# A change to a kernel

A Trainium2 kernel in raw Bass. Each change is traced through the code before it is run; then its result is given, and at the end why.

## The inputs

From the reference program:

~~~python
kernel_name = 'mk_adaln_attn_ffn_d1_seqx_r8_5a3939'
~~~

The reference program's inputs, by name, type and shape:

~~~text
x: float32 [32, 32, 512]
itok_B_0_30: int32 [32]
itok_B_0_7: int32 [32]
L0_cond_weights: float32 [32, 32, 32]
L0_attn_wq: float32 [512, 512]
L0_attn_wk: float32 [512, 512]
L0_attn_wv: float32 [512, 512]
L0_attn_wo: float32 [512, 512]
L0_cond2_W: float32 [512, 512]
L0_cond2_Wr: float32 [8, 512]
L0_cond2_A: float32 [8, 16, 512]
L0_cond2_B: float32 [8, 512, 16]
L0_ffn_up: float32 [16, 32, 128]
L0_ffn_down: float32 [16, 128, 32]
L0_ffn_perm: int32 [512]
~~~

## The kernel

This version passes the check below. Parts that the changes do not touch are left out, as marked.

~~~python
from contextlib import ExitStack
import numpy as np
import concourse.bass as bass
from concourse import mybir
F32 = mybir.dt.float32
F32R = mybir.dt.float32r
I32 = mybir.dt.int32
U32 = mybir.dt.uint32
BF16 = mybir.dt.bfloat16
ALU = mybir.AluOpType
ACT = mybir.ActivationFunctionType
AX_X = mybir.AxisListType.X
P = 128
B, T, D = 32, 32, 512
# ... lines 15 to 18 left out
KC = D // P
TILES = B * T // P
BT = P // T
GT = 2
G = TILES // GT
# ... lines 24 to 30 left out
for _name, _n in [("ident", P), ("cos", T), ("sin", T), ("causal", T), ("head", HG), ("pair", 2),
                  ("pos", 1), ("expert", E), ("pick", E), ("tie", E * E)]:
# ... lines 33 to 35 left out
def constants():
# ... lines 37 to 41 left out
    pos = np.arange(T, dtype=np.float32)
    theta = (np.float32(1.0) / np.float32(10000.0) ** (np.arange(0, HD, 2, dtype=np.float32) / np.float32(HD)))
    angle = np.outer(pos, theta.astype(np.float32)).astype(np.float32)
# ... lines 45 to 50 left out
    put("pos", (p % T)[:, None])
# ... lines 52 to 55 left out
def build(nc, x, xT, who, wcond, wq, wk, wv, wo, w2b, wr, wa, up, down, perm, consts, cols, rows, out):
    ctx = ExitStack()
    with ctx:
# ... lines 59 to 62 left out
        WT = {n: sb(f"{n}T", [P, 2, KC, D], F32R) for n in ("wq", "wk", "wv", "wo", "w2")}
# ... lines 64 to 96 left out
        raw = {"wq": rows_of(pbd0), "wk": rows_of(act0), "wv": rows_of(act1), "wo": rows_of(act0)}
# ... lines 98 to 106 left out
        unperm, y2 = WT["wq"][:, 0, :, :], xc
# ... lines 108 to 132 left out
        unused = cut(G)
# ... lines 134 to 137 left out
        def con(name):
            return cst[:, _AT[name][0]:_AT[name][1]]
        ident = con("ident")
        BANKS = {"A": 2, "S": 2, "F": 4}
# ... lines 142 to 145 left out
        def A(g, k):
            return "A", 8 * g + k
        def S_at(g):
            return 8 * g - 2 if g else 0
        def S_scores(g, i):
            if g == G - 1:
                return ("A", 8 * G + i) if i < 2 else ("S", S_at(g) + i - 2)
            return "S", S_at(g) + i
        def PVi(g, t):
            if g == G - 1:
                return "A", 8 * G + 2 + t
            return "S", S_at(g) + 4 + (2 if g else 1) * t
        def S_down(g, h):
            if g + 1 < G - 1:
                return "S", S_at(g + 1) + 5 + 2 * h
            return "S", S_at(G - 1) + 2 * (g - (G - 2)) + 2 + h
        F_AT = {}
        def f_fill(*names):
            for name in names:
                F_AT[name] = len(F_AT)
        f_fill(("w2", 0), ("w2", 1), ("w2", 2), ("b", 0), ("w2", 3))
        def f_ffn(g):
            f_fill((g, "LR"), (g, "LH"), (g, "W", 0), (g, "LT"))
            if g + 1 < G:
                f_fill((g, "W", 1))
            f_fill((g, "GTR"))
            f_fill(*((g, "UP", r, j) for r in range(2) for j in range(4)))
# ... lines 173 to 187 stand in the diff
            return Fi(name, k)
        def wait_rope(eng, g, i):
            if (g, i) == (0, 3):
                eng.wait_ge(roped_v, 1)
            else:
                eng.wait_ge(roped, ropes_to(g, i))
# ... lines 194 to 196 left out
        COND, Q, K_, V = 0, 2, 4, 6
# ... lines 198 to 208 left out
        def wait_full(eng, item):
            r, n = item
            eng.wait_ge(full[r][n % BANKS[r]], n // BANKS[r] + 1)
        def wait_read(eng, item):
            r, n = item
            eng.wait_ge(free[r][n % BANKS[r]], n // BANKS[r] + 1)
        W_AT = {"wq": 0, "wk": 2, "wv": 4, "wo": 6, "a": 8}
        def wait_w(eng, name, n=2):
            if name == "wo":
                eng.wait_ge(wo_lo, n)
            else:
                eng.wait_ge(w_lo, W_AT[name] + n - (2 if name == "a" else 0))
        def wait_scored(eng, n):
            tile, c = n // KC, n % KC
            if c == KC - 1:
                wait_full(eng, S_scores(tile // GT, 2 * (tile % GT) + 1))
# ... lines 225 to 238 left out
        d_w = {n: sem(f"d_{n}") for n in ("wq", "wk", "wv", "wo", "w2b", "a", "r")}
# ... lines 240 to 243 left out
        d_up, d_dn, d_wgs, d_wg = sem("d_up"), sem("d_dn"), sem("d_wgs"), [sem(f"d_wg{t}") for t in range(GT)]
        w_hi, w_lo, wo_lo = sem("w_hi"), sem("w_lo"), sem("wo_lo")
# ... lines 246 to 270 left out
        w_d = {"wq": wq, "wk": wk, "wv": wv, "wo": wo}
        block = ctx.enter_context(nc.Block())
        @block.sync
        def _(sp):
            def load_x(g):
                sp.dma_start(xs[:, g % XS, :, :], x_d[g]).then_inc(d_x[g], 16)
            def load_xt(g):
                sp.dma_start(xt[:, g % 2, :, :], xT[g]).then_inc(d_xt[g], 16)
            def load_w(name):
                sp.dma_start(raw[name], w_d[name].rearrange("(c p) k -> p c k", p=P)).then_inc(d_w[name], 16)
            sp.dma_start(cst[:, :], consts).then_inc(d_cst, 16)
            wq_rows = wq.rearrange("(c p) k -> p c k", p=P)
            load_x(0)
            sp.dma_start(raw["wq"][:, 0:2, :], wq_rows[:, 0:2, :]).then_inc(d_w["wq"], 16)
            sp.wait_ge(d_wg[0], 16)
# ... lines 286 to 298 stand in the diff
            sp.dma_start(upw[:, :, :], up).then_inc(d_up, 16)
            sp.dma_start(dn[:, :, :], down).then_inc(d_dn, 16)
            sp.dma_start(rT[:, :, :], wr.rearrange("(c p) k -> p c k", p=P)).then_inc(d_w["r"], 16)
            for r in range(2):
                wait_full(sp, A(0, COND + r))
            load_x(2)
            load_xt(0)
            wait_full(sp, prep("w2", KC - 1))
            load_xt(1)
            for r in range(2):
                wait_full(sp, A(1, COND + r))
            load_x(3)
            for r in range(2):
                wait_full(sp, A(2, COND + r))
# ... lines 313 to 319 stand in the diff
                    sp.wait_ge(x1_low, 2 * g + 2)
                    wait_full(sp, Fi(g, "LR"))
# ... lines 322 to 328 stand in the diff
        @block.gpsimd
        def _(pool):
# ... lines 331 to 342 left out
            def perm_rows():
                for c in range(KC):
                    pool.indirect_dma_start(out=raw_w2b[c], out_offset=None, in_=w2b,
                                            in_offset=bass.IndirectOffsetOnAxis(
                                                ap=permc[:, c:c + 1].bitcast(U32), axis=0)
                                            ).then_inc(d_w["w2b"], 16)
            def rope(g, i):
# ... lines 350 to 352 left out
                pool.tensor_tensor(rv, rv, con("sin").unsqueeze(1).to_broadcast([P, 2 * N // T, T]),
                                   ALU.mult).then_inc(rot_sin, 1)
                pool.wait_ge(rot_sin, ropes_to(g, i))
                wait_read(pool, A(g, (Q, K_)[i // 2] + i % 2))
                pool.tensor_tensor(dst, dst, rv, ALU.add).then_inc(roped, 1)
            def k_blocks(g, t, c):
                n = 8 * g + 4 * t + c
                wait_rope(pool, g, 2 + c // 2)
                if g == 0 and t == 1:
                    wait_full(pool, prep("w2", KC - 1))
                if g:
                    wait_scored(pool, n - GT * KC)
                kv = kr[:, c, P * t:P * t + P].rearrange("p (b s) -> p b s", b=BT)
                pool.tensor_tensor(
                    kbd[:, t, c, :, :].rearrange("p b (h s) -> p b h s", h=HG),
                    kv.unsqueeze(2).to_broadcast([P, BT, HG, T]),
                    con("head").unsqueeze(1).unsqueeze(3).to_broadcast([P, BT, HG, T]),
                    ALU.mult).then_inc(kbd_p, 1)
            def kbd_zeros(t):
                wait_full(pool, S_scores(G - 1, 2 * t + 1))
                pool.memset(kbd[:, t, :, :, :], 0.0).then_inc(kbd_zero, 1)
            def wo_los():
                for h in range(2):
                    rows = slice(2 * h, 2 * h + 2)
                    pool.wait_ge(w_hi, W_AT["wo"] + h + 1)
                    pool.tensor_tensor(WT["wo"][:, 1, rows, :], raw["wo"][:, rows, :],
                                       WT["wo"][:, 0, rows, :].bitcast(F32), ALU.subtract).then_inc(wo_lo, 1)
            def add_rows(g, *cs):
                if cs[0] == 0:
                    pool.wait_ge(rows_ready, G - 1)
                    pool.wait_ge(d_x1[g], 16)
                for c in cs:
                    wait_read(pool, S_down(g, c // 2))
# ... lines 386 to 412 left out
            pool.wait_ge(d_w["wk"], 16)
# ... lines 414 to 416 left out
            for t in range(GT):
                for c in range(2):
                    k_blocks(0, t, c)
            wait_w(pool, "wq")
            pool.memset(pbd[:, 0, :, :, :], 0.0).then_inc(pbd_zero, 1)
            for g in range(G):
                more = g + 1 < G
                if more:
# ... lines 425 to 428 left out
                if more:
# ... lines 430 to 432 left out
                if more:
                    for i in range(1, 4):
                        rope(g + 1, i)
                    for t in range(GT):
                        k_blocks(g + 1, t, 1)
                        k_blocks(g + 1, t, 3)
# ... lines 439 to 451 left out
                elif g and more:
                    add_rows(g - 1, 0, 1, 2, 3)
        @block.tensor
        def _(pe):
# ... lines 456 to 459 left out
            def prep_w2(k):
                it = prep("w2", k)
# ... lines 462 to 465 left out
            def prep_b():
                it = prep("b")
# ... lines 468 to 471 left out
            def cond(g, t):
                pe.wait_ge(d_x[g], 16)
                pe.wait_ge(wbd_ready, g + 2 if g else t + 1)
                its = [A(g, COND + r) for r in range(2)]
                if t == 0:
                    for it in its:
                        wait_free(pe, it)
                for c in range(KC):
                    for r, it in enumerate(its):
# ... lines 481 to 486 left out
            def qk(g, name, first, i):
                W = WT[name]
                if name == "wq" and i == 0:
                    for r in range(2):
                        wait_read(pe, A(g, COND + r))
                it = A(g, first + i)
                wait_free(pe, it)
                for k in range(KC):
                    if g == 0 and i == 0 and k % 2 == 0:
                        wait_w(pe, name, k // 2 + 1)
                    for h in range(2):
                        c = 2 * i + h
                        last = mm3(bank(it)[:, N * h:N * h + N],
                                   W[:, 0, k, P * c:P * c + P], W[:, 1, k, P * c:P * c + P],
                                   xc[:, 0, k, :], xc[:, 1, k, :], h == 0 and k == 0, h == 1 and k == KC - 1,
                                   skip=True)
                last.then_inc(s_full(it), 1)
            def v(g, t):
                it = A(g, V + t)
# ... lines 506 to 515 stand in the diff
                for it in its:
                    wait_free(pe, it)
                for r, it in enumerate(its):
                    rows = slice(P // 2 * r, P // 2 * r + T)
# ... lines 520 to 527 stand in the diff
                        for r in range(2):
                            rows = slice(P // 2 * r, P // 2 * r + P // 2)
                            last = pe.matmul(bank(its[r])[T * b:T * b + T, P * c:P * c + P],
                                             qr[rows, c, at:at + T], kbd[rows, t, c, b, :], start=False, stop=True,
                                             skip_group_check=True)
                            if c == KC - 1 and b == BT - 1:
                                last.then_inc(s_full(its[r]), 1)
                    if c < KC - 1:
                        last.then_inc(scored, 1)
            def pv(g, t, c):
                it = PVi(g, t)
                if c == 0:
                    wait_free(pe, it)
                    wait_read(pe, A(g, V + t))
# ... lines 542 to 547 left out
                for e in range(2):
                    for j in range(4):
                        last = pe.matmul(bank(it)[32 * j:32 * j + 32, P * c:P * c + P],
                                         vz_of(g, t)[:, 4 * c + j, HD * e:HD * e + 2 * HD],
                                         pbd_of(g, t, c // 2)[:, HC * (c % 2) + 2 * j + e, :, :],
# ... lines 553 to 559 stand in the diff
                W, o = WT["wo"], attn
                for h in range(2):
                    c = 2 * i + h
                    for k in range(KC):
                        last = mm3(bank(it)[:, N * h:N * h + N],
                                   W[:, 0, k, P * c:P * c + P], W[:, 1, k, P * c:P * c + P],
                                   o[:, 0, k, :], o[:, 1, k, :], k == 0, k == KC - 1)
                last.then_inc(s_full(it), 1)
            def router(g):
# ... lines 569 to 575 stand in the diff
                last.then_inc(s_full(it), 1)
            def lora_down(g, i):
                it = Fi(g, "LH")
                if i == 0:
                    wait_free(pe, it)
                pe.wait_ge(x1_low, 2 * g + i + 1)
                for k in (2 * i, 2 * i + 1):
                    last = mm3(bank(it)[:, 0:N], aT[:, 0, k, :], aT[:, 1, k, :],
                               x1[:, 0, k, :], x1[:, 1, k, :], k == 0, k == KC - 1)
                if i == 1:
                    last.then_inc(s_full(it), 1)
            def turn_logits(g):
                it = Fi(g, "LT")
                wait_free(pe, it)
                wait_read(pe, Fi(g, "LR"))
                for t in range(GT):
                    last = pe.matmul(bank(it)[:, E * t:E * t + E], lg[:, P * t:P * t + P], con("pick"),
                                     start=True, stop=True)
                last.then_inc(s_full(it), 1)
            def turn_gates(g):
                it = Fi(g, "GTR")
                wait_free(pe, it)
                pe.wait_ge(gex_ready, g + 1)
                for t in range(GT):
                    last = pe.transpose(bank(it)[:, P * t:P * t + P],
                                        gex[:, t, :, :].rearrange("p e r -> p (e r)"), ident)
                last.then_inc(s_full(it), 1)
            def experts_base(g, c, ks=range(KC)):
                it = Wi(g, c // 2)
                if c % 2 == 0 and ks[0] == 0:
                    wait_free(pe, it)
                W, h = WT["w2"], c % 2
                for k in ks:
                    mm3(bank(it)[:, N * h:N * h + N], W[:, 0, k, P * c:P * c + P], W[:, 1, k, P * c:P * c + P],
                        x1[:, 0, k, :], x1[:, 1, k, :], h == 0 and k == 0, False, skip=True)
            def experts_lora(g, i):
                it = Wi(g, i)
                pe.wait_ge(hg_ready, g + 1)
                for h in range(2):
                    c = 2 * i + h
                    last = mm3(bank(it)[:, N * h:N * h + N], bT[:, 0, P * c:P * c + P], bT[:, 1, P * c:P * c + P],
                               hg[:, 0, :], hg[:, 1, :], False, h == 1, skip=True)
                last.then_inc(s_full(it), 1)
            def ffn_up(g, r):
                wait_read(pe, Wi(g, r))
                for c in (2 * r, 2 * r + 1):
                    for j in range(4):
                        it = Fi(g, "UP", r, j)
                        if c % 2 == 0:
                            wait_free(pe, it)
                        at = slice(FD * j, FD * j + FD)
                        last = pe.matmul(bank(it)[:, N * (c % 2):N * (c % 2) + N], upw[at, c, :], x2[at, c, :],
                                         start=True, stop=True)
                        if c % 2:
                            last.then_inc(s_full(it), 1)
            def ffn_down(g, c):
                alone = g == G - 1 and c // 2 == 1
                it = Y_chunk(c) if alone else S_down(g, c // 2)
                at = 0 if alone else N * (c % 2)
                if at == 0:
                    wait_free(pe, it)
                for j in range(4):
                    if c % 2 == 0:
                        wait_read(pe, Fi(g, "UP", c // 2, j))
                for j in range(4):
                    last = pe.matmul(bank(it)[32 * j:32 * j + 32, at:at + N],
                                     dn[:, 4 * c + j, :], act[:, c // 2, j, c % 2, :],
                                     start=True, stop=True)
# ... lines 644 to 650 stand in the diff
                    o = 2 * i + h
                    ins = pe.matmul(bank(it)[:, N * h:N * h + N], unperm[:, c, P * o:P * o + P], y2[:, part, c, :],
                                    start=first and h == 0, stop=last and h == 1, skip_group_check=True)
                if last:
                    ins.then_inc(s_full(it), 1)
            def idle_products(n):
# ... lines 657 to 666 stand in the diff
            qk(0, "wk", K_, 1)
            pe.wait_ge(d_w["w2b"], 16 * KC)
# ... lines 669 to 788 stand in the diff
                unpermute(0, 0, i, first=True)
                unpermute(1, 0, i)
            wait_read(pe, S_down(G - 1, 0))
# ... lines 792 to 797 stand in the diff
                pe.wait_ge(y_hi, 3)
                unpermute(3, 0, i)
# ... lines 800 to 804 left out
        def _(sc):
            def copy(dst, src):
                return sc.activation(dst, src, ACT.Copy)
            def w_his(name, src, dst, landed, halves=(0, 1)):
                for h, got in enumerate(landed):
                    if h not in halves:
                        continue
                    if got is not None:
                        sc.wait_ge(got, 16)
                    rows = slice(KC // len(landed) * h, KC // len(landed) * h + KC // len(landed))
                    copy(dst[:, 0, rows, :], src[:, rows, :]).then_inc(w_hi, 1)
            def blocks(g):
                sc.wait_ge(d_wgs, 16)
                for r in range(2):
                    wait_full(sc, A(g - 1, COND + r))
                for b in range(2):
                    i = sc.activation(wbd[:, :, b, :], wg[:, GT * g:GT * g + GT, :], ACT.Copy,
                                      scale=con("pair")[:, b:b + 1])
                i.then_inc(wbd_ready, 1)
            def turned_hi(it, dst):
                wait_full(sc, it)
                copy(dst, bank(it)[:, :]).then_inc(prep_hi, 1)
            def cond_hi(g, r):
                it = A(g, COND + r)
                wait_full(sc, it)
                sc.activation(half_of(0, r), by_half(it), ACT.Copy).then_inc(xc_hi, 1)
            def v_out(g, t):
                it = A(g, V + t)
                if g == 0 and t == 0:
                    sc.wait_ge(vz_zero, 1)
                if GT * g + t >= 3:
                    wait_full(sc, PVi(*divmod(GT * g + t - 3, GT)))
                wait_full(sc, it)
                dst = vz_of(g, t).rearrange("p q (s f) -> p q s f", f=HD)[:, :, 0:3:2, :]
                copy(dst, bank(it)[:, :].rearrange("p (q s f) -> p q s f", s=2, f=HD)).then_inc(s_free(it), 1)
            def exp(g, i):
                wait_read(sc, S_scores(g, i))
                sc.activation(pr[:, i, :, :], pr[:, i, :, :], ACT.Exp, scale=float(HD) ** -0.5
                              ).then_inc(exped, 1)
# ... lines 844 to 849 stand in the diff
                it = Fi(g, "LH")
                wait_full(sc, it)
                copy(hs, bank(it)[:, 0:N]).then_inc(s_free(it), 1)
            def probs_block(g, t, i):
                n = 4 * g + 2 * t + i
                sc.wait_ge(turned, n + 1)
                if n >= 2:
                    wait_pv(sc, 2 * (n - 2) + 1)
                else:
                    sc.wait_ge(pbd_zero, 2)
                for b in range(BT):
                    at = slice(T * b, T * b + T)
                    last = copy(pbd_of(g, t, i)[at, :, b, :], pT(2 * t + i)[at, :, :])
                last.then_inc(pbd_a, 1)
            def split_hi(it, dst, s):
                wait_full(sc, it)
                copy(dst, bank(it)[:, :].rearrange("p (c n) -> p c n", n=dst.shape[-1])).then_inc(s, 1)
            def gelu(g, r):
                for j in range(4):
                    it = Fi(g, "UP", r, j)
                    wait_full(sc, it)
                    if g and j == 0:
                        wait_full(sc, S_down(g - 1, r))
                    sc.activation(act[:, r, j, :, :], bank(it)[:, :].rearrange("p (h n) -> p h n", h=2), ACT.Gelu
                                  ).then_inc(s_free(it), 1)
            def x2_out(g, i):
                it = Wi(g, i)
                wait_full(sc, it)
                copy(x2[:, 2 * i:2 * i + 2, :], bank(it)[:, :].rearrange("p (c n) -> p c n", n=N)
                     ).then_inc(s_free(it), 1)
            def y_out(g, i):
                it = S_down(g, i)
                wait_full(sc, it)
                if g:
                    sc.wait_ge(d_out[g - 1], 16 * KC)
# ... lines 885 to 891 stand in the diff
                wait_full(sc, it)
                copy(y2[:, 0, c, :], bank(it)[:, 0:N]).then_inc(y_hi, 1)
            def o_out(g, t):
                if g + 1 < G:
# ... lines 896 to 902 stand in the diff
            w_his("wq", raw["wq"], WT["wq"], (d_w["wq"], d_wq2), (0,))
            cond_hi(0, 0)
            cond_hi(0, 1)
            w_his("wq", raw["wq"], WT["wq"], (d_w["wq"], d_wq2), (1,))
            w_his("wk", raw["wk"], WT["wk"], (d_w["wk"], None))
            w_his("wv", raw["wv"], WT["wv"], (d_w["wv"], None))
            blocks(1)
            for k in range(KC - 1):
                turned_hi(prep("w2", k), WT["w2"][:, 0, k, :])
            turned_hi(prep("b"), bT[:, 0, :])
            w_his("wo", raw["wo"], WT["wo"], (d_w["wo"], None))
            v_out(0, 0)
            turned_hi(prep("w2", KC - 1), WT["w2"][:, 0, KC - 1, :])
# ... lines 916 to 920 left out
            w_his("a", raw_a, aT, (d_w["a"],))
            for g in range(G):
                more = g + 1 < G
                if g == 0:
                    probs_block(0, 0, 0)
                    probs_block(0, 0, 1)
                    exp(0, 2)
                    exp(0, 3)
                    probs_block(0, 1, 0)
                    v_out(1, 0)
                    o_out(0, 0)
                    probs_block(0, 1, 1)
                    v_out(1, 1)
# ... lines 934 to 955 stand in the diff
                    probs_block(g, 0, 0)
                    h_out(g - 1)
                    gate_exp(g - 1)
                    probs_block(g, 0, 1)
                    exp(g, 2)
                    exp(g, 3)
                    gelu_table(g - 1)
                    o_out(g, 0)
# ... lines 964 to 990 stand in the diff
        def _(ve):
            steps = [0]
# ... lines 993 to 1003 left out
            def w_los(name, src, dst, n, halves=(0, 1)):
                for h in halves[:n]:
                    rows = slice(KC // n * h, KC // n * h + KC // n)
                    ve.wait_ge(w_hi, W_AT[name] + h + 1)
                    ve.tensor_tensor(dst[:, 1, rows, :], src[:, rows, :], dst[:, 0, rows, :].bitcast(F32),
                                     ALU.subtract).then_inc(w_lo, 1)
            def w2_los(*ks):
                for k in ks:
                    split_lo(prep("w2", k), WT["w2"][:, 0, k, :], WT["w2"][:, 1, k, :], prep_hi,
                             k + 1 if k < KC - 1 else KC + 1)
            def cond_lo(g, r):
                it = A(g, COND + r)
                ve.wait_ge(xc_hi, GT * g + r + 1)
                wait_full(ve, it)
                ve.tensor_tensor(half_of(1, r), by_half(it), half_of(0, r).bitcast(F32), ALU.subtract
                                 ).then_inc(s_free(it), 1)
            def first_blocks(t):
                ve.wait_ge(d_wg[t], 16)
                for b in range(2):
                    i = ve.tensor_scalar(wbd[:, t, b, :], wg[:, t, :], con("pair")[:, b:b + 1], None, ALU.mult)
                i.then_inc(wbd_ready, 1)
            def blocks(g):
                ve.wait_ge(d_wgs, 16)
                for r in range(2):
                    wait_full(ve, A(g - 1, COND + r))
                for b in range(2):
                    i = ve.tensor_scalar(wbd[:, :, b, :], wg[:, GT * g:GT * g + GT, :],
                                         con("pair")[:, b:b + 1], None, ALU.mult)
                i.then_inc(wbd_ready, 1)
            def rope(g, i):
                n = 4 * g + i
                it = A(g, (Q, K_)[i // 2] + i % 2)
# ... lines 1036 to 1046 left out
                ve.tensor_tensor(dst, src.rearrange("p (c d) -> p c d", d=T),
                                 con("cos").unsqueeze(1).to_broadcast([P, 2 * N // T, T]), ALU.mult
                                 ).then_inc(s_free(it), 1)
                if (g, i) == (0, 3):
                    rv = rot_of(g, i).rearrange("p c (b d) -> p (c b) d", d=T)
                    ve.wait_ge(rot_v, 1)
                    ve.tensor_tensor(rv, rv, con("sin").unsqueeze(1).to_broadcast([P, 2 * N // T, T]),
# ... lines 1054 to 1057 left out
            def k_blocks(g, t, c):
                n = 8 * g + 4 * t + c
                wait_rope(ve, g, 2 + c // 2)
                if g == 0 and t == 1:
                    wait_full(ve, prep("w2", KC - 1))
                if g:
                    wait_scored(ve, n - GT * KC)
                kv = kr[:, c, P * t:P * t + P].rearrange("p (b s) -> p b s", b=BT)
                ve.tensor_tensor(
                    kbd[:, t, c, :, :].rearrange("p b (h s) -> p b h s", h=HG),
                    kv.unsqueeze(2).to_broadcast([P, BT, HG, T]),
                    con("head").unsqueeze(1).unsqueeze(3).to_broadcast([P, BT, HG, T]),
                    ALU.mult).then_inc(kbd_v, 1)
            def max_shift(g, i):
                it = S_scores(g, i)
# ... lines 1073 to 1079 left out
            def sums(g, i):
                n = 4 * g + i
                ve.wait_ge(exped, n + 1)
                ve.tensor_reduce(sm[:, i, :], pr[:, i, :, :], AX_X, ALU.add).then_inc(summed, 1)
                ve.wait_ge(summed, n + 1)
                ve.reciprocal(mx[:, i, :], sm[:, i, :]).then_inc(recip, 1)
# ... lines 1086 to 1096 left out
                last.then_inc(pbd_v, 1)
            def o_lo(g, t):
                at = slice(P * t, P * t + P)
# ... lines 1100 to 1106 stand in the diff
                ve.tensor_tensor(half, bank(it)[:, :].rearrange("p (c n) -> p c n", n=N), half, ALU.add
                                 ).then_inc(s_free(it), 1)
            def x1_lo(g, i):
# ... lines 1110 to 1113 left out
            def unpermuter():
                wait_full(ve, A(G - 1, Q + 1))
# ... lines 1116 to 1119 left out
            def y_lo_half():
                split_lo(S_down(G - 1, 0), y2[:, 0, 0:2, :], y2[:, 1, 0:2, :], y_hi, 1)
# ... lines 1122 to 1127 left out
            def x2_second():
                it = Wi(G - 1, 1)
                wait_full(ve, it)
# ... lines 1131 to 1137 stand in the diff
                                 ).then_inc(s_free(it), 1)
            def logits_out(g):
                it = Fi(g, "LR")
                wait_full(ve, it)
                ve.tensor_copy(lg, bank(it)[:, 0:N]).then_inc(s_free(it), 1)
# ... lines 1143 to 1147 left out
            def gates_top(g):
                it = Fi(g, "LT")
# ... lines 1150 to 1161 left out
                tie = con("tie").rearrange("p (e f) -> p e f", e=E).unsqueeze(1).to_broadcast(pairs)
# ... lines 1163 to 1173 left out
            def gate_h(g):
                it = Fi(g, "GTR")
                wait_full(ve, it)
                wait_read(ve, Fi(g, "LH"))
# ... lines 1178 to 1184 left out
            ve.tensor_scalar(idx[:, :], ids[:, 0, :], float(T), con("pos"), ALU.mult, ALU.add).then_inc(idx_ready, 1)
            step(ve.tensor_copy(langf, ids[:, 1, :]))
            step(ve.tensor_tensor(bias, con("expert").unsqueeze(1).to_broadcast([P, TILES, E]),
                                  langf.unsqueeze(2).to_broadcast([P, TILES, E]), ALU.is_equal))
            step(ve.tensor_scalar(bias, bias, LANG_BIAS, None, ALU.mult))
            ve.tensor_copy(mask_b[:, :], con("causal")).then_inc(mask_ready, 1)
            for r in range(2):
                rows = slice(P // 2 * r, P // 2 * r + T)
                ve.tensor_copy(ident_b[rows, :, :], con("ident")[rows, rows].unsqueeze(1).to_broadcast([T, BT, T])
                               ).then_inc(mask_ready, 1)
            ve.wait_ge(d_permc, 16)
            step(ve.tensor_copy(permf, permc[:, :]))
# ... lines 1197 to 1233 stand in the diff
                    gates_out(g - 1)
                    max_shift(g, 3)
                    gate_h(g - 1)
                    sums(g, 2)
                    sums(g, 3)
                    turn(g, 2)
                    probs_half(0)
                    turn(g, 3)
                    probs_half(1)
# ... lines 1243 to 1251 stand in the diff
                    turn(g, 0)
                    turn(g, 1)
                    gate_h(g - 1)
                    rope(g + 1, 0)
                    sums(g, 2)
                    sums(g, 3)
# ... lines 1258 to 1264 left out
                    k_blocks(g + 1, 0, 0)
                    k_blocks(g + 1, 0, 2)
                    o_lo(g, 0)
                    k_blocks(g + 1, 1, 0)
                    k_blocks(g + 1, 1, 2)
                    o_lo(g, 1)
                else:
                    w2_los(2)
                    max_shift(0, 2)
                    max_shift(0, 3)
                    split_lo(prep("b"), bT[:, 0, :], bT[:, 1, :], prep_hi, KC)
                    rope(1, 0)
                    sums(0, 2)
                    sums(0, 3)
                    w2_los(3)
# ... lines 1280 to 1286 left out
                    k_blocks(1, 0, 0)
                    k_blocks(1, 0, 2)
                    o_lo(0, 1)
                    k_blocks(1, 1, 0)
                    k_blocks(1, 1, 2)
                if more:
                    max_shift(g + 1, 0)
                    max_shift(g + 1, 1)
                if g == 0:
                    w_los("a", raw_a, aT, 1)
                add_x(g, 0)
                if more:
                    sums(g + 1, 0)
                x1_lo(g, 0)
                if g + 2 == G:
                    sums(G - 1, 1)
                add_x(g, 1)
                if g + 2 < G:
# ... lines 1305 to 1315 stand in the diff
            unpermuter()
            x2_second()
# ... lines 1318 to 1363 left out
~~~

## The check

Each version is built for the chip and then run in the instruction-level simulator with its race detector on. The run must end, and the outputs must be finite and agree with the reference within bounds. A version can fail by a data race, a semaphore race, a deadlock, NaN or inf, wrong values, a read of memory that it has not written, or a refusal by the build. The simulator fills memory that was never written with NaN and refuses most reads of bytes that still belong to an earlier tile.

## Change 1, to the kernel above

~~~diff
--- before.py
+++ after.py
@@ -173,15 +173,20 @@
         for _g in range(G):
             if _g:
                 f_ffn(_g - 1)
-            f_fill((_g, "WO", 0), (_g, "WO", 1))
+            if _g + 1 < G:
+                f_fill((_g, "WO", 0), (_g, "WO", 1))
         f_ffn(G - 1)
-        f_fill((G - 1, "UN", 0), (G - 1, "UN", 1))
+        f_fill((G - 1, "UN", 1))
         def Fi(*name):
             return "F", F_AT[name]
         def Wi(g, i):
-            return ("A", 8 * G + 4) if (g, i) == (G - 1, 1) else Fi(g, "W", i)
+            return ("A", 8 * G + 6) if (g, i) == (G - 1, 1) else Fi(g, "W", i)
+        def WOi(g, i):
+            return ("A", 8 * G + 4 + i) if g == G - 1 else Fi(g, "WO", i)
         def Y_chunk(c):
-            return ("A", 8 * G + 5) if c == KC - 1 else S_down(G - 1, c // 2)
+            return ("A", 8 * G + 7) if c == KC - 1 else S_down(G - 1, c // 2)
+        def UNi(i):
+            return Fi(G - 1, "UN", 1) if i else ("A", 8 * G + 8)
         def vz_of(g, t):
             return vz[:, (GT * g + t) % 3, :, :]
         def prep(name, k=0):
@@ -286,13 +291,14 @@
             sp.dma_start(raw["wq"][:, 2:4, :], wq_rows[:, 2:4, :]).then_inc(d_wq2, 16)
             sp.wait_ge(d_wg[1], 16)
             load_w("wk")
-            load_w("wv")
             sp.wait_ge(d_seq, 16)
             sp.dma_start(rows, seq_rows).then_inc(d_rows, 16)
-            load_x(1)
+            sp.wait_ge(d_w["wk"], 16)
+            load_w("wv")
             sp.wait_ge(d_rows, 16)
             sp.dma_start(wg[:, GT:TILES, :],
                          rows.rearrange("(t b) (c d) -> (b c) t d", b=BT, c=T)[:, GT:TILES, :]).then_inc(d_wgs, 16)
+            load_x(1)
             wait_w(sp, "wk")
             load_w("wo")
             sp.dma_start(raw_a, wa.rearrange("(c p) k -> p c k", p=P)).then_inc(d_w["a"], 16)
@@ -313,7 +319,7 @@
             sp.dma_start(col_no, cols).then_inc(d_cols, 16)
             for g in range(G - 1):
                 for i in range(2):
-                    wait_read(sp, Fi(g, "WO", i))
+                    wait_read(sp, WOi(g, i))
                 sp.dma_start(out_d[g], xt[:, g % 2, :, :]).then_inc(d_x1[g], 16)
                 if g + 2 < G:
                     sp.wait_ge(d_x1[g], 16)
@@ -322,7 +328,7 @@
                     load_xt(g + 2)
             for i in range(2):
                 at = slice(2 * i, 2 * i + 2)
-                wait_read(sp, Fi(G - 1, "UN", i))
+                wait_read(sp, UNi(i))
                 sp.dma_start(out_d[G - 1][:, at, :], xt[:, (G - 1) % 2, at, :]).then_inc(d_out[G - 1], 16)
             for g in range(G):
                 sp.wait_ge(d_out[g], 16 * KC if g < G - 1 else 16 * 2)
@@ -506,10 +512,12 @@
                 wait_free(pe, it)
                 W = WT["wv"]
                 for k in range(KC):
+                    if g == 0 and t == 0 and k % 2 == 0:
+                        wait_w(pe, "wv", k // 2 + 1)
                     last = mm3(bank(it)[:, :], xc[:, 0, k, P * t:P * t + P], xc[:, 1, k, P * t:P * t + P],
                                W[:, 0, k, :], W[:, 1, k, :], k == 0, k == KC - 1)
                 last.then_inc(s_full(it), 1)
-            def scores(g, t):
+            def score_masks(g, t):
                 its = [S_scores(g, 2 * t + r) for r in range(2)]
                 if g == 0 and t == 0:
                     pe.wait_ge(mask_ready, 3)
@@ -520,8 +528,12 @@
                     pe.matmul(bank(it)[:, :], ident_b[rows, :, :],
                               mask_b[rows, :].unsqueeze(1).to_broadcast([T, NH // 2, T]),
                               start=True, stop=False, skip_group_check=True)
-                wait_rope(pe, g, 3)
-                for c in range(KC):
+            def scores(g, t, cs=range(KC)):
+                its = [S_scores(g, 2 * t + r) for r in range(2)]
+                if cs[0] == 0:
+                    score_masks(g, t)
+                    wait_rope(pe, g, 3)
+                for c in cs:
                     wait_kbd(pe, g, t, c)
                     for b in range(BT):
                         at = P * t + T * b
@@ -553,7 +565,7 @@
                                          start=(e == 0), stop=(e == 1), skip_group_check=True)
                 last.then_inc(pv_done if c < KC - 1 else s_full(it), 1)
             def wo_proj(g, i):
-                it = Fi(g, "WO", i)
+                it = WOi(g, i)
                 wait_free(pe, it)
                 for t in range(GT):
                     wait_read(pe, PVi(g, t))
@@ -569,7 +581,7 @@
                 it = Fi(g, "LR")
                 wait_free(pe, it)
                 for i in range(2):
-                    wait_read(pe, Fi(g, "WO", i))
+                    wait_read(pe, WOi(g, i))
                 for k in range(KC):
                     last = pe.matmul(bank(it)[T * k:T * k + T, 0:N], rT[:, k, :], xt[:, g % 2, k, :],
                                      start=True, stop=True, skip_group_check=True)
@@ -644,7 +656,7 @@
                 if c % 2 or alone:
                     last.then_inc(s_full(it), 1)
             def unpermute(c, part, i, first=False, last=False):
-                it = Fi(G - 1, "UN", i)
+                it = UNi(i)
                 if first:
                     wait_free(pe, it)
                 for h in range(2):
@@ -657,10 +669,11 @@
                 for _ in range(n):
                     pe.matmul(rings["S"][0][:, 0:P], ident, ident, start=True, stop=True)
             pe.wait_ge(d_cst, 16)
-            idle_products(16)
+            low, high = (0, 1), (2, 3)
+            idle_products(10)
             cond(0, 0)
             cond(0, 1)
-            idle_products(6)
+            idle_products(5)
             qk(0, "wq", Q, 0)
             qk(0, "wq", Q, 1)
             qk(0, "wk", K_, 0)
@@ -669,120 +682,102 @@
             for k in range(KC - 1):
                 prep_w2(k)
             prep_b()
-            wait_w(pe, "wv")
             v(0, 0)
-            scores(0, 0)
             prep_w2(KC - 1)
             v(0, 1)
+            scores(0, 0)
             cond(1, 0)
             cond(1, 1)
             scores(0, 1)
             for g in range(G):
-                more = g + 1 < G
-                if g:
-                    router(g - 1)
+                if 0 < g < G - 1:
                     lora_down(g - 1, 0)
                     lora_down(g - 1, 1)
-                    if more:
-                        experts_base(g - 1, 0)
-                        turn_logits(g - 1)
-                    else:
-                        turn_logits(g - 1)
-                        experts_base(g - 1, 0)
-                    experts_base(g - 1, 1)
-                    experts_base(g - 1, 2)
-                    if not more:
-                        turn_gates(g - 1)
-                    experts_base(g - 1, 3)
-                if more:
+                    for c in range(KC):
+                        experts_base(g - 1, c)
                     qk(g + 1, "wq", Q, 0)
-                    if g:
-                        turn_gates(g - 1)
+                    turn_gates(g - 1)
                     qk(g + 1, "wq", Q, 1)
-                else:
+                    experts_lora(g - 1, 0)
+                    experts_lora(g - 1, 1)
+                    qk(g + 1, "wk", K_, 0)
+                    qk(g + 1, "wk", K_, 1)
+                    ffn_up(g - 1, 0)
                     for c in range(KC):
                         pv(g, 0, c)
-                if g:
-                    experts_lora(g - 1, 0)
-                    experts_lora(g - 1, 1)
-                if g == 0:
-                    pv(0, 0, 0)
-                    pv(0, 0, 1)
-                    qk(1, "wk", K_, 0)
-                    pv(0, 0, 2)
-                    pv(0, 0, 3)
-                    qk(1, "wk", K_, 1)
-                    v(1, 0)
-                    pv(0, 1, 0)
-                    pv(0, 1, 1)
-                    v(1, 1)
-                    pv(0, 1, 2)
-                    pv(0, 1, 3)
-                    wait_w(pe, "wo")
-                elif more:
-                    qk(g + 1, "wk", K_, 0)
-                    ffn_up(g - 1, 0)
-                    pv(g, 0, 0)
-                    pv(g, 0, 1)
-                    qk(g + 1, "wk", K_, 1)
                     ffn_up(g - 1, 1)
-                    pv(g, 0, 2)
-                    pv(g, 0, 3)
                     v(g + 1, 0)
+                    v(g + 1, 1)
                     ffn_down(g - 1, 0)
                     ffn_down(g - 1, 1)
-                    v(g + 1, 1)
                     for c in range(KC):
                         pv(g, 1, c)
                     ffn_down(g - 1, 2)
                     ffn_down(g - 1, 3)
+                elif g == 0:
+                    qk(1, "wq", Q, 0)
+                    qk(1, "wq", Q, 1)
+                    qk(1, "wk", K_, 0)
+                    for c in range(KC):
+                        pv(0, 0, c)
+                    qk(1, "wk", K_, 1)
+                    v(1, 0)
+                    v(1, 1)
+                    for c in range(KC):
+                        pv(0, 1, c)
+                    wait_w(pe, "wo")
                 else:
+                    lora_down(g - 1, 0)
+                    lora_down(g - 1, 1)
+                    for c in range(KC):
+                        experts_base(g - 1, c)
+                    turn_gates(g - 1)
+                    for c in range(KC):
+                        pv(g, 0, c)
+                    experts_lora(g - 1, 0)
+                    experts_lora(g - 1, 1)
                     ffn_up(g - 1, 0)
+                    for c in range(KC):
+                        pv(g, 1, c)
                     ffn_up(g - 1, 1)
-                    pv(g, 1, 0)
-                    pv(g, 1, 1)
-                    ffn_down(g - 1, 0)
-                    ffn_down(g - 1, 1)
-                    pv(g, 1, 2)
-                    pv(g, 1, 3)
-                    ffn_down(g - 1, 2)
-                    ffn_down(g - 1, 3)
                 if g + 2 < G:
                     cond(g + 2, 0)
                     cond(g + 2, 1)
-                if more:
+                if g + 1 < G:
                     scores(g + 1, 0)
                 wo_proj(g, 0)
                 wo_proj(g, 1)
-                if more:
-                    scores(g + 1, 1)
-                if g == 0:
-                    wait_read(pe, prep("w2", KC - 1))
-                    wait_read(pe, prep("b"))
-                    wait_w(pe, "a", 1)
-                    pe.wait_ge(d_w["r"], 16)
-                    pe.wait_ge(d_up, 16)
-                    pe.wait_ge(d_dn, 16)
-            low, high = (0, 1), (2, 3)
+                if g + 1 < G:
+                    scores(g + 1, 1, low)
+                    if g == 0:
+                        wait_read(pe, prep("w2", KC - 1))
+                        wait_read(pe, prep("b"))
+                        wait_w(pe, "a", 1)
+                        pe.wait_ge(d_w["r"], 16)
+                        pe.wait_ge(d_up, 16)
+                        pe.wait_ge(d_dn, 16)
+                    router(g)
+                    scores(g + 1, 1, high)
+                    turn_logits(g)
+            ffn_down(G - 2, 0)
+            ffn_down(G - 2, 1)
+            router(G - 1)
+            ffn_down(G - 2, 2)
+            ffn_down(G - 2, 3)
+            turn_logits(G - 1)
             lora_down(G - 1, 0)
-            router(G - 1)
-            experts_base(G - 1, 0, low)
-            experts_base(G - 1, 1, low)
-            turn_logits(G - 1)
             lora_down(G - 1, 1)
-            experts_base(G - 1, 0, high)
-            experts_base(G - 1, 1, high)
+            experts_base(G - 1, 0)
             turn_gates(G - 1)
+            experts_base(G - 1, 1)
+            experts_lora(G - 1, 0)
             experts_base(G - 1, 2)
-            experts_lora(G - 1, 0)
+            ffn_up(G - 1, 0)
             experts_base(G - 1, 3)
-            ffn_up(G - 1, 0)
             experts_lora(G - 1, 1)
-            ffn_up(G - 1, 1)
             ffn_down(G - 1, 0)
             ffn_down(G - 1, 1)
-            ffn_down(G - 1, 2)
-            ffn_down(G - 1, 3)
+            ffn_up(G - 1, 1)
             pe.wait_ge(unperm_ready, KC)
             pe.wait_ge(y_hi, 1)
             for i in range(2):
@@ -792,6 +787,8 @@
             for i in range(2):
                 unpermute(0, 1, i)
                 unpermute(1, 1, i)
+            ffn_down(G - 1, 2)
+            ffn_down(G - 1, 3)
             for i in range(2):
                 pe.wait_ge(y_hi, 2)
                 unpermute(2, 0, i)
@@ -844,6 +841,8 @@
             def gate_exp(g):
                 sc.wait_ge(gap, g + 1)
                 sc.activation(odds, odds, ACT.Exp).then_inc(gexp, 1)
+            def exp_table():
+                sc.activation(unused[:, G - 1:G], con("pos"), ACT.Exp)
             def gelu_table(g):
                 sc.activation(unused[:, g:g + 1], con("pos"), ACT.Gelu)
             def h_out(g):
@@ -885,7 +884,7 @@
                 copy(y[:, 2 * i:2 * i + 2, :], bank(it)[:, :].rearrange("p (c n) -> p c n", n=N)
                      ).then_inc(s_free(it), 1)
             def y_his(i):
-                wait_full(sc, Fi(G - 1, "WO", 1))
+                wait_full(sc, WOi(G - 1, 1))
                 split_hi(S_down(G - 1, i), y2[:, 0, 2 * i:2 * i + 2, :], y_hi)
             def y_hi_chunk(c):
                 it = Y_chunk(c)
@@ -896,7 +895,7 @@
                     wait_full(sc, A(g + 1, V + t))
                 split_hi(PVi(g, t), attn[:, 0, :, P * t:P * t + P], o_hi)
             def x1_out(g, i):
-                wait_read(sc, Fi(g, "WO", i))
+                wait_read(sc, WOi(g, i))
                 copy(x1[:, 0, 2 * i:2 * i + 2, :], xt[:, g % 2, 2 * i:2 * i + 2, :]).then_inc(x1_hi, 1)
             sc.dma_start(ids[:, :, :], who).then_inc(d_ids, 16)
             sc.dma_start(permc[:, :], perm).then_inc(d_permc, 16)
@@ -934,22 +933,22 @@
                     o_out(0, 1)
                 elif more:
                     h_out(g - 1)
+                    gate_exp(g - 1)
                     exp(g, 2)
-                    gate_exp(g - 1)
                     exp(g, 3)
                     gelu_table(g - 1)
                     probs_block(g, 0, 0)
+                    probs_block(g, 0, 1)
                     x2_out(g - 1, 0)
                     x2_out(g - 1, 1)
                     gelu(g - 1, 0)
-                    probs_block(g, 0, 1)
+                    probs_block(g, 1, 0)
+                    o_out(g, 0)
                     gelu(g - 1, 1)
-                    probs_block(g, 1, 0)
                     v_out(g + 1, 0)
-                    o_out(g, 0)
-                    y_out(g - 1, 0)
                     probs_block(g, 1, 1)
                     v_out(g + 1, 1)
+                    y_out(g - 1, 0)
                     o_out(g, 1)
                     y_out(g - 1, 1)
                 else:
@@ -964,27 +963,28 @@
                     x2_out(g - 1, 0)
                     x2_out(g - 1, 1)
                     gelu(g - 1, 0)
+                    o_out(g, 1)
                     gelu(g - 1, 1)
-                    o_out(g, 1)
-                    y_out(g - 1, 0)
-                    y_out(g - 1, 1)
+                    exp_table()
                 if more:
                     exp(g + 1, 0)
                     exp(g + 1, 1)
                 x1_out(g, 0)
                 if g + 2 < G:
-                    wait_full(sc, Fi(g, "WO", 1))
+                    wait_full(sc, WOi(g, 1))
                     cond_hi(g + 2, 0)
                 x1_out(g, 1)
                 if g + 2 < G:
                     cond_hi(g + 2, 1)
+            y_out(G - 2, 0)
+            y_out(G - 2, 1)
+            gate_exp(G - 1)
             h_out(G - 1)
-            gate_exp(G - 1)
             gelu_table(G - 1)
             x2_out(G - 1, 0)
             gelu(G - 1, 0)
+            y_his(0)
             gelu(G - 1, 1)
-            y_his(0)
             for c in (2, 3):
                 y_hi_chunk(c)
         @block.vector
@@ -1100,7 +1100,7 @@
                 o = attn
                 split_lo(PVi(g, t), o[:, 0, :, at], o[:, 1, :, at], o_hi, GT * g + t + 1)
             def add_x(g, i):
-                it = Fi(g, "WO", i)
+                it = WOi(g, i)
                 half = xt[:, g % 2, 2 * i:2 * i + 2, :]
                 wait_full(ve, it)
                 ve.wait_ge(d_xt[g], 16)
@@ -1131,7 +1131,7 @@
                 ve.tensor_copy(x2[:, 2:4, :], bank(it)[:, :].rearrange("p (c n) -> p c n", n=N)
                                ).then_inc(s_free(it), 1)
             def add_ffn(i):
-                it = Fi(G - 1, "UN", i)
+                it = UNi(i)
                 half = xt[:, (G - 1) % 2, 2 * i:2 * i + 2, :]
                 wait_full(ve, it)
                 ve.tensor_tensor(half, bank(it)[:, :].rearrange("p (c n) -> p c n", n=N), half, ALU.add
@@ -1197,37 +1197,37 @@
             for g in range(G - 1):
                 ve.tensor_scalar(row_at[:, g, :], permc[:, :], 1.0, float(D * g), ALU.mult, ALU.add
                                  ).then_inc(rows_ready, 1)
-            w_los("wq", raw["wq"], WT["wq"], 2, (0,))
             first_blocks(0)
             first_blocks(1)
+            w_los("wq", raw["wq"], WT["wq"], 2, (0,))
             cond_lo(0, 0)
             cond_lo(0, 1)
             w_los("wq", raw["wq"], WT["wq"], 2, (1,))
-            w_los("wk", raw["wk"], WT["wk"], 2)
+            w_los("wk", raw["wk"], WT["wk"], 2, (0,))
             rope(0, 0)
+            w_los("wk", raw["wk"], WT["wk"], 2, (1,))
             rope(0, 1)
             w_los("wv", raw["wv"], WT["wv"], 2, (0,))
             rope(0, 2)
             w_los("wv", raw["wv"], WT["wv"], 2, (1,))
             rope(0, 3)
+            w2_los(0)
             k_blocks(0, 0, 2)
             k_blocks(0, 0, 3)
-            w2_los(0)
+            k_blocks(0, 1, 2)
+            k_blocks(0, 1, 3)
             max_shift(0, 0)
             max_shift(0, 1)
-            k_blocks(0, 1, 2)
-            k_blocks(0, 1, 3)
-            sums(0, 0)
-            sums(0, 1)
             w2_los(1)
             cond_lo(1, 0)
+            sums(0, 0)
+            cond_lo(1, 1)
+            sums(0, 1)
             turn(0, 0)
-            cond_lo(1, 1)
             turn(0, 1)
             for g in range(G):
                 more = g + 1 < G
                 if g and not more:
-                    logits_out(g - 1)
                     turn(g, 1)
                     gates_top(g - 1)
                     max_shift(g, 2)
@@ -1243,9 +1243,8 @@
                     o_lo(g, 0)
                     o_lo(g, 1)
                 elif g:
-                    logits_out(g - 1)
+                    gates_top(g - 1)
                     max_shift(g, 2)
-                    gates_top(g - 1)
                     max_shift(g, 3)
                     gates_out(g - 1)
                     sums(g, 1)
@@ -1305,11 +1304,12 @@
                     cond_lo(g + 2, 0)
                 if g + 2 == G:
                     turn(G - 1, 0)
-                if g + 1 == G:
+                if more:
                     logits_out(g)
                 x1_lo(g, 1)
                 if g + 2 < G:
                     cond_lo(g + 2, 1)
+            logits_out(G - 1)
             gates_top(G - 1)
             gates_out(G - 1)
             gate_h(G - 1)
~~~

### Trace

1. Diff in order.
 - Ring maps: the last group's WO moves from F to A36/A37; Wi(3,1) to A38; Y_chunk(3) to A39; UNi(0) to A40; UNi(1) stays in F.
 - SP: wv is loaded after d_w["wk"] and x(1) after the wgs load. The d_x1 and d_out waits use WOi and UNi.
 - PE: v(0,0) waits for wv by halves. scores takes cs, with score_masks split off. wo_proj, router and unpermute use the new names. idle_products is shorter, and the schedule is rewritten.
 - Scalar: adds exp_table (`unused` column 3), reorders iterations 1 to 3 and moves y_out(2,*) past the loop. gate_exp(3) goes before h_out(3), and y_his(0) before gelu(3,1).
 - Vector: early reorder, and logits_out(g) moves to the end of iteration g.

2. A ring (G=4, two banks). Scores(3,0/1) are A32/A33 and PV(3) is A34/A35. WO A36 follows A34 in bank 0, and `wait_read(pe, PVi(g, t))` plus wait_free cover it. A38 follows A36, freed by add_x(3,0). A39 follows A37, freed by add_x(3,1). A40 follows A38, freed by x2_second. PE issues unpermute into A40 before ffn_down(3,3) fills A39. Does that break a count? Semaphores are per bank (`n % BANKS[r]`): A40 waits on bank 0 alone, A39 on bank 1 alone. Within each bank the order holds.

3. F ring (four banks). Prep is 0 to 4 and WO(0) 5,6. LR(0)=7, LH=8, W0=9, LT=10, W1=11, GTR=12, UP=13..20, WO(1)=21,22. The last group has LR=53, LH=54, W0=55, LT=56, GTR=57, UP=58..65 and UN1=66. turn_logits(0) now fills LT 10 before LH 8 and W0 9. These are banks 2, 0 and 1, so no bank is reordered; LT 10 follows WO 6, which add_x frees. Last group: LR 53 follows 49, LT 56 follows 52, GTR 57 follows LR 53, UP 59 follows W0 55, and UN1 66 follows UP 62, read by gelu(3,1). Every name requested exists: no visible caller asks for Fi(3,"WO",i) or Fi(3,"UN",0).

4. S ring. Scores(1) are 6..9, PV(1,0)=10, down(0,0)=11, PV(1,1)=12, down(0,1)=13. New PE order in iteration 1: pv(1,0), ffn_down 0/1, pv(1,1), ffn_down 2/3. It matches. Tail: down(2)=24,25 after scores S22,S23; down(3)=26,27. S26 waits for y_out(2,0), which precedes gate_exp(3) on Scalar. No reversal within a bank.

5. Startup. Does vector k_blocks(0,1,2) ahead of max_shift deadlock on prep("w2",3)? prep_w2(3) is F4 and needs F0 read, done by w2_los(0), which now precedes the k_blocks. PE reaches it after v(0,0), needing A4 free, from rope(0,2), also earlier. v(0,1) needs rope(0,3), earlier again. w_lo increments still run wq, wk, wv in order: v(0,0) waits for 5 then 6, rows 0:2 then 2:4, matching its k. w_los(wk, half 1) after rope(0,0) needs only qk(0,wq,0), whose weights are already split. The load of wo into act0 still waits for w_lo 4. SP's new wait for wk depends on a DMA already issued.

6. xc reuse. cond_hi(1) and cond_lo(1) overwrite xc after cond(1) is full. cond(1) is issued after v(0,1), and the Trainium skill's TensorE page says matmuls complete in program order. o_out(g,t) keeps its wait on V(g+1,t). Closed.

7. Iteration 0. v(1,1) now precedes pv(0,1). It needs A13 free, from rope(1,3), whose exact place is left out. k_blocks(1,0,2), which needs it through wait_rope, stands before o_lo(0,1), and nothing printed makes rope 3 wait for pv(0,1). No cycle appears.

8. Iterations 1 and 2. PE issues qk wk1 before ffn_up(0) and needs rope(g+1,1). Vector reaches the ropes after gate_h(g-1), which needs turn_gates, issued before qk wq1. turn_gates needs gates_out, whose gexp follows h_out, whose lora_down is first on PE. Scalar probs_block(g,0,1) precedes x2_out; its turn(g,1) precedes gate_h, so that closes too. o_out(g,0) waits for V(g+1,0), behind ffn_up(g-1,1), whose banks gelu(g-1,0) frees earlier on Scalar. pv(g,1) needs o_lo(g,0), which needs that o_out. y_out(g-1,0) frees S11 only for ffn_down 2, after pv(g,1). No cycle.

9. router(g) sits between score halves. It waits for WOi reads. Vector does max_shift(g+1,0/1) and, at g=0, w_los("a") before add_x, and none needs the high half. rT, aT, up and down waits remain before router(0). The group left open in S is not disturbed, because the router starts in an F bank. scored is still incremented once per c below 3.

10. lg: can logits_out(g) overwrite it before turn_logits(g-1) reads it? gates_top(g-1) in iteration g awaits LT full first. For logits_out(3), gates_top(2) does the same. x1_out(g) needs add_x(g), after wo_proj(g), which follows experts_base(g-1) on PE. load_xt(g+2) still waits for x1_low and LR full.

11. `unused[:, G - 1:G]` is written by exp_table and again by gelu_table(3), where earlier calls each used their own column. Is that an unordered pair on Scalar? After exp_table come x1_out(3,0) with x1_hi, vector x1_lo, lora_down(3), LH full, then Scalar's h_out(3) waits for it before gelu_table(3). The Trainium skill's PSUM page gives Scalar a strict FIFO queue, and the existing code increments only on the last of several activations, so the x1_hi increment covers exp_table. The queue has waited before the second write.

12. Last iteration and tail. Scalar: o_out(3,0), x2_out, gelu(2,0), o_out(3,1), gelu(2,1). PE: pv(3,0), experts_lora, ffn_up(2,0), pv(3,1), ffn_up(2,1). pv(3,1) needs no gelu. gate_exp(3) needs LT(3); turn_logits(3) precedes lora_down(3), so moving it before h_out is consistent. y_his(0) needs ffn_down(3,1), issued before ffn_up(3,1). UN1 then needs gelu(3,1), fed by that ffn_up. y_hi 2 and 3 need ffn_down(3,2/3), now issued before those waits. Part-1 products follow wait_read of S_down(3,0). Final stores wait for UNi reads.

13. Pool's last-group lines are left out. add_rows(2) now waits for a later y_out(2), and the printed lines show nothing downstream of it that y_out needs. d_out[1] comes from add_rows(1) in iteration 2. The riskiest new access is the A40 accumulation beside A38/A39, closed by `wait_free(pe, it)` on x2_second's read; next is exp_table's reused column, closed by h_out's wait. The forecast is a pass.

Verdict before the run: it passes the check (chance of passing: 82 in 100).

### Result

The version passed the check. It also gave the right result on a Trainium2 chip.

## Why change 1 passed

A near version failed with a data race:

~~~text
RaceCondition: Single-core race (core 0)
READ(wvT) without proper synchronization with prior op WRITE(wvT) which is Activation instruction #10, but this READ is only synchronized with Activation instructions through #9.
Prior Instruction I-2516 : ACT Activation out=[dt.float32r@wvT_set+1024:[[4096, 128], [1, 1024]]] in=[dt.float32@act_set+3072:[[4096, 128], [1, 1024]], 0, 1, 0] func=ActivationFunctionType.Copy  update:S[w_hi]++1
[cut]
~~~

From that version to this one:

~~~diff
--- before.py
+++ after.py
@@ -513,4 +513,6 @@
                 W = WT["wv"]
                 for k in range(KC):
+                    if g == 0 and t == 0 and k % 2 == 0:
+                        wait_w(pe, "wv", k // 2 + 1)
                     last = mm3(bank(it)[:, :], xc[:, 0, k, P * t:P * t + P], xc[:, 1, k, P * t:P * t + P],
                                W[:, 0, k, :], W[:, 1, k, :], k == 0, k == KC - 1)
~~~

The easiest place to break is the first read of `WT["wv"]` by the matmuls of `v(0, 0)`. The change drops `wait_w(pe, "wv")` ahead of the call and puts `wait_w(pe, "wv", k // 2 + 1)` inside it. At k = 0 PE waits for `w_lo` 5 (rows 0:2), at k = 2 for 6 (rows 2:4). Vector raises each count only after waiting on the matching `w_hi`, so one wait covers Scalar's copy and Vector's remainder.

The near version lacks those two lines. What remained was `wait_free` on A6, met when `rope(0, 2)` has read A4. On Vector that rope follows `w_los("wv", ..., (0,))`, which waited for `w_hi` 5, but it precedes the call for half 1. The message fits: PE is ordered through Activation #9, likely the copy of rows 0:2, while #10 writes `wvT_set+1024`, 1024 elements a partition, which is rows 2:4 of part 0. The reading instruction is cut, so that it is the k = 2 or 3 matmul of `v(0, 0)` is likely.

The rule is the message's: a read must be ordered after the write it uses. The semaphore counts come from the code. The near version on a chip is not run.

The trace in hindsight. The forecast was right. Step 5 decided it: "v(0,0) waits for 5 then 6, rows 0:2 then 2:4", which recounts from `W_AT["wv"]` = 4 and six ordered `w_lo` increments. It did not note that the bank wait alone orders only the first half. Steps 7, 10 and 13 leaned in part on left-out lines: the place of `rope(1, 3)`, the body of `gates_top`, and Pool's last-group code. The pass settles, for the simulator, that these give no deadlock or race, and that the second write of `unused` column 3 is ordered; the chip run gave the right result.

To carry over. When a wait ahead of a call is split or moved inside it, match each semaphore count to the rows read next, and check what the remaining bank waits order: here they covered only the first half of the weight.
